# A change to a kernel

A Trainium2 kernel in raw Bass. Each change is traced through the code before it is run; then its result is given, and at the end why.

## The inputs

From the reference program:

~~~python
kernel_name = 'mk_conv_preact_d2_conv_nchw128_1a9ae1'
~~~

The reference program's inputs, by name, type and shape:

~~~text
x: float32 [16, 128, 64, 64]
L0_conv_g_pos: float32 [3, 128, 128, 3, 3]
L0_conv_g_neg: float32 [3, 128, 128, 3, 3]
L0_conv_bias: float32 [128]
L0_conv_input_factor: float32 []
L0_conv_output_factor: float32 []
L1_conv_Wq: float32 [64, 128]
L1_conv_Wk: float32 [64, 128]
L1_conv_Wv: float32 [64, 128]
L1_conv_B: float32 [64, 64]
L1_conv_Wm: float32 [128, 64]
~~~

## The kernel

This version passes the check below. Parts that the changes do not touch are left out, as marked.

~~~python
from contextlib import ExitStack
import concourse.bass as bass
from concourse import mybir
ALU = mybir.AluOpType
ACT = mybir.ActivationFunctionType
F32 = mybir.dt.float32
F16 = mybir.dt.float16
I16 = mybir.dt.int16
P = 128
B, H, W = 16, 64, 64
NP = 3
IC = 64
GROUP = 4
EPS = 1e-5
ROWS = 16
NG = H // ROWS
PX = ROWS * W
HALF = PX // 2
TILES = ROWS // 4
HPX = 2 * PX
HALVES = 2
STEPS = HALVES * NP
SLOTS = 6 * STEPS
RING = 4
# ... lines 25 to 40 stand in the diff
X_MOMENTS = 15
COMBINE = (20, 0)
DOUBLE = (17, 35)
RESIDUAL = (23, 8)
BIAS = (17, 32)
X1_STATS = (26, 31, 8, 9)
X1_SPREAD = 12
X1_GROUP = 15
LOW = (28, 33, 8, 11)
X1_MOMENTS = 15
LEVEL = (17, 19, 20, 24)
QUANTISE = (18, 20, 21, 25)
SQUARE = (19, 21, 24, 26)
CUBIC = (20, 22, 27, 33)
TRANSFORM = (26, 29, 3, 11)
HIGH = (30, 32, 6, 14)
LAST_ORDER = (("keys_values", 0), ("keys_values", 1), ("sums", 0), ("keys_values", 2), ("sums", 1),
              ("keys_values", 3), ("queries", 0), ("sums", 2), ("queries", 1), ("sums", 3), ("queries", 2),
              ("mix", 0), ("queries", 3), ("mix", 1), ("mix", 2), ("mix", 3))
LEVELS = 127.0
C = 0.6 / LEVELS
ALPHA = 0.1 * C * C
WSCALE = 64.0
STEP = 2.0 ** -8
CSCALE = 4.0
PRODUCTS = 6
KAPPA = C * 0.01 / STEP / CSCALE
CLIP = 16.0 / STEP
ROOT = (KAPPA * ALPHA) ** 0.5
def conv_layers_kernel(nc, x, g_pos, g_neg, bias, in_factor, out_factor, Wq, Wk, Wv, Bm, Wm, out):
    x_v = x.rearrange("b c h w -> c b (h w)")
    out_v = out.rearrange("b c h w -> c b (h w)")
    gp_v = g_pos.rearrange("i o c y x -> o i (c y x)")
    gn_v = g_neg.rearrange("i o c y x -> o i (c y x)")
    ctx = ExitStack()
    with ctx:
        def sb(name, shape, dt=F32):
            return ctx.enter_context(nc.sbuf_tensor(name, shape, dt))
        def sem(name):
            return ctx.enter_context(nc.semaphore(name))
        xr = [sb(f"xr{i}", [P, H * W]) for i in range(RING)]
        f = sb("f", [P, H + 2, W])
        T = sb("T", [P, 2, 3, H // 4, 2, W], F16)
        shared = sb("shared", [P, NP * 4 * 3 * P + 4 * 3 * P])
        y2 = [shared[:, k * PX:(k + 1) * PX] for k in range(2)]
        pieces = [shared[:, 4 * PX + k * HALF:4 * PX + (k + 1) * HALF] for k in range(4)]
        t32 = sb("t32", [P, 3, TILES, 2, W])
        WH = sb("WH", [P, NP, 3, PRODUCTS, P], F16)
        WL = sb("WL", [P, NP, 3, PRODUCTS, P], F16)
        q16 = [sb(f"q16{i}", [P, PX], I16) for i in range(2)]
        m2 = sb("m2", [P, 2, HALF])
# ... lines 92 to 158 left out
        last_pair = ctx.enter_context(nc.psum_tensor("L", [P, 2, HALF], F32))
        L = [last_pair[:, i, :] for i in range(2)]
# ... lines 161 to 171 left out
        consts_made = sem("consts_made")
# ... lines 173 to 218 left out
        passed = [sem("passed0"), sem("passed1")]
        totalled = [sem("totalled0"), sem("totalled1")]
        averaged = [sem("averaged0"), sem("averaged1")]
        spread = [sem("spread0"), sem("spread1")]
        grouped = [sem("grouped0"), sem("grouped1")]
        gstats = [sem("gstats0"), sem("gstats1")]
        gmean = [sem("gmean0"), sem("gmean1")]
        gvar = [sem("gvar0"), sem("gvar1")]
        pool_step = [sem("pool_step0"), sem("pool_step1")]
        scale_made = sem("scale_made")
        scale_ready = sem("scale_ready")
        z_scale = sem("z_scale")
        zf_ready = sem("zf_ready")
        z_made = sem("z_made")
        zl_ready = sem("zl_ready")
        zh_ready = sem("zh_ready")
        last_zf = sem("last_zf")
        last_zl = sem("last_zl")
        kv_ready = sem("kv_ready")
        exp_ready = sem("exp_ready")
        ekv_ready = sem("ekv_ready")
        nd_ready = sem("nd_ready")
        den_log = sem("den_log")
        guess_ready = sem("guess_ready")
        rec_ready = sem("rec_ready")
        refined = sem("refined")
        last_ratio = sem("last_ratio")
        q_ready = sem("q_ready")
        q_copied = sem("q_copied")
        weighted = sem("weighted")
        o_ready = sem("o_ready")
        mix_ready = sem("mix_ready")
        evicted = sem("evicted")
        y_added = [sem("y_added0"), sem("y_added1")]
        second_done = sem("second_done")
        def waits_apart(eng, *waits):
            values = [v if isinstance(v, int) else eng.to_reg(v) for _, v in waits]
            eng.wait_ge(consts_made, 1)
            for (s, _), v in zip(waits, values):
                eng.wait_ge(s, v)
        def turn_pair(n):
            return (A[0], A[1], last_pair)[min(n, 2)]
        def turned(n):
            return turn_pair(n)[:, :, :].rearrange("p a n -> p (a n)")[:, 0:PRODUCTS * P]
        def tap_weights(i):
            return gp[:, i * CK:(i + 1) * CK].rearrange("p (c y x) -> p x y c", y=3, x=3)
        PLACE = ((0, 0), (2, 0), (2, 1), (1, 0), (1, 1), (0, 1))
        block = ctx.enter_context(nc.Block())
        def f_rows(q):
            return f[:, 1 + q * ROWS:1 + (q + 1) * ROWS, :].rearrange("p r w -> p (r w)")
        def integers(q):
# ... lines 270 to 276 stand in the diff
            prev2, prev = images[:2]
            last = B - 1 if isinstance(p, int) and p >= B - 1 else None
            if prev2:
                table = TAIL if last and p - 2 == B - 2 else STEADY
                for k, at in enumerate(table[name]):
                    if at == slot + SLOTS:
                        return p - 2, 2, k
            if prev and (images[2] or not last):
                table = TAIL if last and p - 1 == B - 2 else STEADY
                for k, at in enumerate(table[name]):
                    if at == slot:
                        return p - 1, 3, k
            return None
        def phases(eng, phase):
            phase(0, 0, (False, False, True, True))
            phase(1, 1, (False, True, True, True))
            for p in range(2, 2 + RING):
                phase(p, p % RING, (True, True, True, True))
            with eng.Fori(2 + RING, B - 5, RING) as p:
                for k in range(RING):
                    phase(p + k, (2 + k) % RING, (True, True, True, True))
            phase(B - 2, (B - 2) % RING, (True, True, True, True))
            phase(B - 1, (B - 1) % RING, (True, True, True, False))
            phase(B, B % RING, (True, True, False, False))
        @block.sync
        def _(sp):
            def load(image, m, g):
                cols = slice(g * PX, (g + 1) * PX)
                sp.dma_start(xr[m][:, cols].rearrange("p (a n) -> p a n", a=1),
                             x_v[:, bass.ds(image, 1), cols]).then_inc(loaded[g], 16)
            def store(image, m, k):
                if isinstance(image, int) and image == B - 1:
                    sp.wait_ge(second_done, k + 1)
                else:
                    sp.wait_ge(y_added[k % 2], nth(image, 32, 16 * (k // 2) + 15))
                cols = slice(k * PX, (k + 1) * PX)
                sp.dma_start(out_v[:, bass.ds(image, 1), cols],
                             xr[m][:, cols].rearrange("p (a n) -> p a n", a=1)
                             ).then_inc(stored[k], 16)
            for g in range(NG):
                load(0, 0, g)
            for t, src in ((gp, gp_v), (gn, gn_v)):
                sp.dma_start(t[:, 0:CK], src[:, 0, :]).then_inc(g_loaded[0], 16)
            sp.dma_start(inf[:, :], in_factor.partition_broadcast(P)).then_inc(factors_loaded, 16)
            sp.dma_start(bcol[:, :], bias.rearrange("(c a) -> c a", a=1)).then_inc(factors_loaded, 16)
            sp.dma_start(outf[:, :], out_factor.partition_broadcast(P)).then_inc(factors_loaded, 16)
            for i in range(1, NP):
                sp.dma_start(gp[:, i * CK:(i + 1) * CK], gp_v[:, i, :]).then_inc(g_loaded[i], 16)
                sp.dma_start(gn[:, i * CK:(i + 1) * CK], gn_v[:, i, :]).then_inc(g_loaded[i], 16)
            sp.dma_start(wqk_in[0:IC, :], Wq).then_inc(small_loaded, 16)
            sp.dma_start(wqk_in[IC:P, :], Wk).then_inc(small_loaded, 16)
# ... lines 328 to 337 left out
            def phase(p, m, images):
# ... lines 339 to 342 left out
                if isinstance(p, int) and p == 0:
                    sp.wait_ge(w_turned, 9)
                    sp.wait_ge(sums_made, NP)
                if isinstance(p, int) and p == 1:
                    sp.wait_ge(w_diff, NP)
                    sp.wait_ge(small_turned, 1)
                if nxt and not (isinstance(p, int) and p + 2 >= B):
# ... lines 350 to 355 left out
                    store(p - 1, (m + 3) % RING, 0)
                if not cur:
                    for k in range(NG):
                        store(p - 1, (m + 3) % RING, k)
            phases(sp, phase)
            for k in range(NG):
                sp.wait_ge(stored[k], 16 * B)
        @block.tensor
        def _(pe):
            def turn_weights(i, y):
                if y == 0:
                    pe.wait_ge(sums_made, i + 1)
                d = tap_weights(i)
                n = i * 3 + y
                if n >= 3:
                    pe.wait_ge(w_done, n)
                bank = turned(n)
                for j in range(PRODUCTS):
                    src = d[:, 0 if j == 0 else 2, y, :] if j in (0, 5) else U[:, i, j - 1, y, :]
                    last = nc.tensor.matmul(bank[:, j * P:(j + 1) * P], src,
                                            (eye4 if j == 5 else ident)[:, :], start=True, stop=True)
                last.then_inc(w_turned, 1)
            def turn_small():
                pe.wait_ge(small_loaded, 16 * 7)
                pe.wait_ge(w_done, 9)
                nc.tensor.transpose(L[0][:, 0:P], wqk_in, ident[:, :])
                nc.tensor.transpose(L[0][:, P:P + IC], wv_in[0:IC, :], ident[0:IC, 0:IC])
                nc.tensor.transpose(L[1][:, 0:P], bm_in, ident[:, :])
                nc.tensor.transpose(L[1][:, P:2 * P], wm_in, ident[:, :]).then_inc(small_turned, 1)
            def taps(bank, plane, parity, h, j, fresh):
                pair, e = PLACE[j]
                tiles = slice(2 * h * TILES, 2 * (h + 1) * TILES)
                out = bank.rearrange("p (t w) -> p t w", w=W)
                for y, lo, hi in ((1, 0, W), (0, 1, W), (2, 0, W - 1)):
                    wh, wl = WH[:, plane, y, j, :], WL[:, plane, y, j, :]
                    th, tl = (T[:, part, pair, tiles, e, y - 1 + lo:y - 1 + hi] for part in range(2))
                    to = out[:, :, lo:hi]
                    nc.tensor.matmul(to, wh, th, start=fresh and y == 1, stop=False, skip_group_check=True)
                    nc.tensor.matmul(to, wh, tl, start=False, stop=False, skip_group_check=True)
                    done = nc.tensor.matmul(to, wl, th, start=False, stop=y == 2, skip_group_check=True)
                return done
            def others_read(p, slots, images):
                prev2, prev, cur, nxt = images
                for slot in slots:
                    if slot == X_GROUP and nxt:
                        pe.wait_ge(gvar[0], nth(p + 1, 1, 0))
                    if slot == X1_GROUP and prev:
                        pe.wait_ge(gvar[1], nth(p - 1, 1, 0))
                second_read(p, slots, images)
            def second_read(p, slots, images):
                for slot in slots:
# ... lines 407 to 413 stand in the diff
                prev2, prev, cur, nxt = images
                h, i = divmod(n, NP)
                if j == 2:
                    if i == 0:
                        pe.wait_ge(th_ready, nth(p, NP * NG, NP * (2 * h + 2) - 1))
                        pe.wait_ge(tl_ready, nth(p, NG, 2 * h + 1))
                    if not prev and h == 0:
                        pe.wait_ge(w_done, 3 * (i + 1))
                    if prev or n:
                        pe.wait_ge(m2_copied, nth(p, STEPS, n - 1))
                    if n:
                        others_read(p, range(6 * n - 6, 6 * n), images)
                    elif prev:
                        earlier = (not (isinstance(p, int) and p <= 2), prev2, True, True)
                        others_read(p - 1, range(SLOTS - 6, SLOTS), earlier)
                if j == 1 and (prev or n >= 2):
                    pe.wait_ge(rounded, nth(p, STEPS, n - 2))
                bank = (low_pair if j in (2, 4) else A[n % 2])[:, j // 3, :]
                done = taps(bank, i, parity, h, j, True)
                if j == 4:
                    done.then_inc(low_ready, 1)
                if j == 3:
                    done.then_inc(mid_ready, 1)
            def outer(p, parity, n, j):
                h, i = divmod(n, NP)
                if j == 0:
                    pe.wait_ge(mid_mixed, nth(p, STEPS, n))
                done = taps(A[n % 2][:, j // 5, :], i, parity, h, j, False)
                if j == 5:
                    done.then_inc(conv_ready, 1)
            def group_stats(which, image):
                pe.wait_ge(spread[which], nth(image, 1, 0))
                nc.tensor.matmul(low_pair[:, which, 0:GROUP + 1], gsum[:, :], gin[which][:, :],
                                 start=True, stop=True).then_inc(grouped[which], 1)
            def project(bank, cols, w, parts=range(3), crossed=False):
                high, low = (t[:, cols * IC:(cols + 1) * IC] for t in wqkv)
                for m in parts:
                    lhsT, rhs = ((high, zh[w]), (low, zh[w]), (high, zl[w]))[m]
                    for h in range(2):
                        src = rhs[:, h * HALF:(h + 1) * HALF]
                        out = bank[h * IC:(h + 1) * IC, :]
                        if crossed:
                            src = rhs.rearrange("p (r c n) -> p c r n", r=2, n=QUART)[:, h]
                            out = by_half(out)
                        last = nc.tensor.matmul(out, lhsT, src, start=m == 0, stop=m == 2, skip_group_check=True)
                return last
            def keys_values(image, k, w):
                pe.wait_ge(zh_ready, nth(image, NG, k))
                if isinstance(image, int) and image == 0 and k == 0:
# ... lines 463 to 468 stand in the diff
                    pe.wait_ge(last_zl, k // 2 + 1)
                elif isinstance(image, int) and image == B - 1:
                    pe.wait_ge(zl_ready, nth(image, 2 * NG, k))
                else:
                    pe.wait_ge(zl_ready, nth(image, 2 * NG, 2 * k + 1))
                project(banks[w][0], 1, w, (2,))
                project(banks[w][1], 2, w, (2,)).then_inc(kv_ready, 1)
            def numerator_denominator(image, k, w):
                waits_apart(pe, (ekv_ready, nth(image, NG, k)))
                for out, src in zip(sums[w], (ek[w], ekv[w])):
                    for c in range(2):
                        for r in range(2):
                            rows = slice(r * IC, (r + 1) * IC)
                            last = nc.tensor.matmul(out[c * IC:(c + 1) * IC, r, :], eb2[rows, rows],
                                                    src[rows, c * QUART:(c + 1) * QUART], start=True, stop=True)
                last.then_inc(nd_ready, 1)
            def queries():
                project(low_pair[:, 0, :], 0, 0, crossed=True).then_inc(q_ready, 1)
            def last_queries(k):
                pe.wait_ge(last_ratio, k + 1)
                project(banks[k][0], 0, k, crossed=True).then_inc(q_ready, 1)
            def mix(w, out):
                for part in range(2):
                    at = slice(part * QUART, (part + 1) * QUART)
                    for r in range(2):
                        rows = slice(r * IC, (r + 1) * IC)
                        for c in range(2):
                            cols = slice(c * IC, (c + 1) * IC)
                            last = nc.tensor.matmul(out[r][cols, at], wmf[rows, cols], rec[w][rows, at],
                                                    start=True, stop=True)
                last.then_inc(mix_ready, 1)
# ... lines 500 to 506 stand in the diff
                        others_read(p, range(6 * n, slot), images)
                    elif slot == 0:
                        pe.wait_ge(m2_copied, nth(p - 1, STEPS, STEPS - 1))
                        others_read(p - 1, range(SLOTS - 6, SLOTS), (True, True, True, False))
                    else:
                        others_read(p, range(slot), images)
                    if X_GROUP == slot and images[3]:
# ... lines 514 to 527 stand in the diff
                for slot in range(SLOTS):
                    n, place = divmod(slot, 6)
                    if cur and place < 4:
                        middle(p, m % 2, n, (2, 4, 1, 3)[place], images)
                    if place >= 4 and n == 0 and prev and cur:
                        outer(p - 1, 1 - m % 2, STEPS - 1, (0, 5)[place - 4])
                    if slot == 1 and not cur:
                        outer(p - 1, 1 - m % 2, STEPS - 1, 0)
                        outer(p - 1, 1 - m % 2, STEPS - 1, 5)
                    if place >= 4 and n > 0 and cur:
                        outer(p, m % 2, n - 1, (0, 5)[place - 4])
                    if not prev and slot in (2, 3, 4, 8, 9, 10):
                        turn_weights(1 + slot // 6, place - 2)
                    if not prev and slot == 13:
                        turn_small()
                    if slot == X_GROUP and nxt:
                        pe.wait_ge(m2_copied, nth(p, STEPS, n))
                        second_read(p, range(6 * n, slot), images)
                        group_stats(0, p + 1)
                    if slot == X1_GROUP and prev:
                        if cur:
                            pe.wait_ge(m2_copied, nth(p, STEPS, n))
                            second_read(p, range(6 * n, slot), images)
                        else:
                            second_read(p, range(slot), images)
                        group_stats(1, p - 1)
                    second_layer(p, slot, images)
                if not cur:
                    for stage, k in LAST_ORDER:
                        if stage == "keys_values":
                            keys_values(p - 1, k, k)
                        elif stage == "sums":
                            numerator_denominator(p - 1, k, k)
                        elif stage == "queries":
                            last_queries(k)
                        else:
                            pe.wait_ge(o_ready, nth(p - 1, NG, k))
                            mix(k, banks[k])
            pe.wait_ge(consts_made, 1)
            group_stats(0, 0)
            for y in range(3):
                turn_weights(0, y)
            phases(pe, phase)
        @block.scalar
        def _(act):
            def high_weights(i):
                for y in range(3):
                    n = 3 * i + y
                    act.wait_ge(w_turned, n + 1)
                    nc.scalar.copy(WH[:, i, y, :, :].rearrange("p j o -> p (j o)"), turned(n)).then_inc(w_high, 1)
            def small_weights():
# ... lines 579 to 585 left out
            def level(image, m, q):
# ... lines 587 to 589 left out
                if not (isinstance(image, int) and image == 0 and q < 2):
# ... lines 591 to 593 left out
            def cubic(image, q):
                b = q % 2
                act.wait_ge(quantised, nth(image, NG, q))
                if not (isinstance(image, int) and image == 0):
# ... lines 598 to 600 left out
            def rows_high(image, parity, g):
                act.wait_ge(t_ready, nth(image, NG, g))
                if not (isinstance(image, int) and image == 0):
# ... lines 604 to 626 left out
            def channel_stats(which, src, image, q, before):
                if q == 0:
                    if not (isinstance(image, int) and image == 0):
# ... lines 630 to 658 left out
                    act.wait_ge(minus_made, nth(p, STEPS, n - 1))
                nc.scalar.copy(m2[:, :, :], low_pair[:, :, :]).then_inc(m2_copied, 1)
            def adc_round(p, n, first):
                h, i = divmod(n, NP)
                act.wait_ge(conv_ready, nth(p, STEPS, n))
                if not first or h:
                    act.wait_ge(first_done if i else summed, nth(p, HALVES, h - 1))
                nc.scalar.copy(u[i].rearrange("p (t k c) -> p k t c", k=4, c=W)[:, 0:4:3],
                               A[n % 2][:, :, :].rearrange("p e (t w) -> p e t w", w=W)).then_inc(rounded, 1)
            def double(p, h):
                act.wait_ge(rounded, nth(p, STEPS, NP * h))
                act.wait_ge(inner_made, nth(p, STEPS, NP * h))
                nc.scalar.activation(u[0], u[0], ACT.Identity, scale=2.0).then_inc(doubled, 1)
            def add_bias(p, m, h):
                xh = xr[m][:, h * HPX:(h + 1) * HPX]
                nc.scalar.activation(xh, xh, ACT.Identity, bias=bcol[:, :]).then_inc(biased, 1)
            def z_high(image, m, k, w):
                if k == 0:
                    act.wait_ge(z_scale, nth(image, 1, 0))
                nc.scalar.activation(zh[w], xr[m][:, k * PX:(k + 1) * PX], ACT.Identity,
                                     bias=bi2[:, :], scale=rs[1][:, :]).then_inc(zh_ready, 1)
            def z_split(image, m, k):
                if k == 0:
                    act.wait_ge(z_scale, nth(image, 1, 0))
                if k or not (isinstance(image, int) and image == 0):
                    act.wait_ge(zl_ready, nth(image, 2 * NG, 2 * k - 1))
                nc.scalar.activation(z32[:, :], xr[m][:, k * PX:(k + 1) * PX], ACT.Identity,
                                     bias=bi2[:, :], scale=rs[1][:, :]).then_inc(z_made, 1)
                act.wait_ge(z_made, nth(image, NG, k))
                if k or not (isinstance(image, int) and image == 0):
                    act.wait_ge(q_ready, nth(image, NG, k - 1))
                nc.scalar.copy(zh[0], z32[:, :]).then_inc(zh_ready, 1)
            def exponent(image, k, w):
                act.wait_ge(kv_ready, nth(image, NG, k))
                nc.scalar.activation(ek[w], banks[w][0], ACT.Exp, scale=1.0 / WSCALE).then_inc(exp_ready, 1)
            def guess(image, k, w):
                act.wait_ge(nd_ready, nth(image, NG, k))
                nc.scalar.activation(by_half(ek[w]), sums[w][0], ACT.Ln).then_inc(den_log, 1)
                act.wait_ge(den_log, nth(image, NG, k))
                nc.scalar.activation(rec[w], ek[w], ACT.Exp, scale=-1.0).then_inc(guess_ready, 1)
            def copy_queries(image, k):
                act.wait_ge(q_ready, nth(image, NG, k))
                nc.scalar.copy(q32, low_pair[:, 0, :]).then_inc(q_copied, 1)
            def evict(image, k):
                act.wait_ge(mix_ready, nth(image, NG, k))
                if k >= 2 or not (isinstance(image, int) and image == 0):
                    act.wait_ge(y_added[k % 2], nth(image, 32, 16 * (k // 2) - 1))
                nc.scalar.activation(y2[k % 2].rearrange("p (r c n) -> p c r n", r=2, n=QUART),
                                     low_pair[:, :, :].rearrange("p c (r n) -> p c r n", r=2), ACT.Identity,
                                     scale=1.0 / WSCALE).then_inc(evicted, 1)
            def second_layer(p, m, slot, images):
# ... lines 710 to 722 stand in the diff
            def phase(p, m, images):
                prev2, prev, cur, nxt = images
                first = not prev
                before, two_before, after = (m + 3) % RING, (m + 2) % RING, (m + 1) % RING
                for slot in range(SLOTS):
                    n, place = divmod(slot, 6)
                    if first and slot == 0:
                        level(0, 0, 3)
                    if first and slot == 1:
                        cubic(0, 3)
                    if place == 0 and n < 2 and prev and cur:
                        adc_round(p - 1, STEPS - 2 + n, False)
                    if not cur and slot in (0, 2):
                        adc_round(p - 1, STEPS - 2 + slot // 2, False)
                    if place == 0 and n >= 2 and cur:
                        adc_round(p, n - 2, first)
                    if place == 2 and cur:
                        copy_m2(p, n, first)
                    second_layer(p, m, slot, images)
                    if first and slot in (3, 9):
                        high_weights(1 + slot // 9)
                    if first and slot == 14:
                        small_weights()
                    if nxt and slot in X_STATS:
                        q = X_STATS.index(slot)
                        stats_x(p + 1, after, q, (0, p + 1, q - 1) if q else (1, p - 1, 1) if prev else (0, p, 3))
                    if not cur and slot == X1_STATS[2]:
                        last_stats(before)
                    if prev and cur and slot in X1_STATS[2:]:
                        q = X1_STATS.index(slot)
                        stats_x1(p - 1, before, q,
                                 (1, p - 1, 2) if q == 3 else (0, p + 1, 3) if nxt else (1, p - 1, 1))
                    if cur and slot in X1_STATS[:2]:
                        q = X1_STATS.index(slot)
                        stats_x1(p, m, q, (1, p, 0) if q else (1, p - 1, 3) if prev else (0, p + 1, 3))
                    if cur and slot in DOUBLE:
                        double(p, DOUBLE.index(slot))
                    if cur and slot in BIAS:
                        add_bias(p, m, BIAS.index(slot))
                    if cur and slot in HIGH[2:]:
                        rows_high(p, m % 2, HIGH.index(slot))
                    if nxt and slot in LEVEL:
                        level(p + 1, after, LEVEL.index(slot))
                    if nxt and slot in SQUARE:
                        cubic(p + 1, SQUARE.index(slot))
                    if nxt and slot in HIGH[:2]:
                        rows_high(p + 1, 1 - m % 2, HIGH.index(slot))
                if not cur and prev:
                    z_high(p - 1, before, 0, 0)
                    z_high(p - 1, before, 1, 1)
# ... lines 773 to 780 left out
            act.wait_ge(consts_made, 1)
# ... lines 782 to 797 left out
        def _(dve):
# ... lines 799 to 876 left out
            def group_moments(which, image):
# ... lines 878 to 880 left out
                waits_apart(dve, (gstats[which], nth(image, 1, 0)))
# ... lines 882 to 893 left out
            def mixed(p, slot):
# ... lines 895 to 897 left out
                return () if isinstance(p, int) and p == 0 else (p - 1, STEPS - 1)
            def transform(image, g, mixed):
                dve.wait_ge(f_ready, nth(image, NG, min(g + 1, NG - 1)))
                if not (isinstance(image, int) and image == 0 and g == 0):
                    dve.wait_ge(th_ready, nth(image, NP * NG, NP * g - 1))
                    dve.wait_ge(tl_ready, nth(image, NG, g - 1))
                if mixed:
                    dve.wait_ge(mid_mixed, nth(mixed[0], STEPS, mixed[1]))
# ... lines 906 to 933 left out
            def mix_middle(p, n, images):
# ... lines 935 to 945 left out
                elif prev:
# ... lines 947 to 982 left out
                dve.wait_ge(inner_made, nth(p, STEPS, NP * h + 2))
                nc.vector.tensor_scalar(u[2], u[2], CLIP, -CLIP, ALU.min, ALU.max).then_inc(clipped_last, 1)
                dve.wait_ge(summed, nth(p, HALVES, h))
                dve.wait_ge(clipped_last, nth(p, HALVES, h))
                nc.vector.tensor_tensor(u[1], u[1], u[2], ALU.add).then_inc(combined, 1)
                dve.wait_ge(combined, nth(p, HALVES, h))
                dve.wait_ge(biased, nth(p, HALVES, h))
                nc.vector.scalar_tensor_tensor(out=xh, in0=u[1], scalar=fin[:, :], in1=xh, op0=ALU.mult, op1=ALU.add
                                               ).then_inc(first_done, 1)
            def last_residual(m):
                p, h = B - 1, 1
                dve.wait_ge(rounded, nth(p, STEPS, NP * h + 2))
                dve.wait_ge(inner_made, nth(p, STEPS, NP * h + 2))
                dve.wait_ge(summed, nth(p, HALVES, h))
                dve.wait_ge(biased, nth(p, HALVES, h))
                for c in range(2):
                    cols = slice(c * PX, (c + 1) * PX)
                    xh = xr[m][:, (2 + c) * PX:(3 + c) * PX]
                    nc.vector.tensor_scalar(u[2][:, cols], u[2][:, cols], CLIP, -CLIP, ALU.min, ALU.max
                                            ).then_inc(clipped_last if c else tail_part, 1)
                    if c:
                        dve.wait_ge(clipped_last, nth(p, HALVES, h))
                    else:
                        dve.wait_ge(tail_part, 1)
                    nc.vector.tensor_tensor(u[1][:, cols], u[1][:, cols], u[2][:, cols], ALU.add
                                            ).then_inc(combined if c else tail_part, 1)
                    if c:
                        dve.wait_ge(combined, nth(p, HALVES, h))
                    else:
                        dve.wait_ge(tail_part, 2)
                    nc.vector.scalar_tensor_tensor(out=xh, in0=u[1][:, cols], scalar=fin[:, :], in1=xh,
                                                   op0=ALU.mult, op1=ALU.add).then_inc(first_done if c else tail_part, 1)
            def last_sums(m):
                count = 1.0 * PX
                dve.wait_ge(first_done, HALVES * B)
                for h in range(2):
                    at = 3 * PX + h * HALF
                    nc.vector.bn_stats(hst[:, h, :], xr[m][:, at:at + HALF]).then_inc(tail_stats, 1)
                dve.wait_ge(tail_stats, 2)
                nc.vector.bn_aggr(hmv[:, :], hst[:, 0:2, :].rearrange("p a b -> p (a b)")).then_inc(tail_stats, 1)
                dve.wait_ge(tail_stats, 3)
                nc.vector.tensor_scalar(hch[:, :], hmv[:, 0:1], shift[1][:, :], None, ALU.add).then_inc(tail_stats, 1)
                dve.wait_ge(tail_stats, 4)
                nc.vector.tensor_scalar(moments[1][:, 0, 3:4], hch[:, :], count, None, ALU.mult).then_inc(tail_moments, 1)
                nc.vector.scalar_tensor_tensor(out=hmv[:, 0:1], in0=hch[:, :], scalar=hch[:, :], in1=hmv[:, 1:2],
                                               op0=ALU.mult, op1=ALU.add).then_inc(tail_stats, 1)
                dve.wait_ge(tail_stats, 5)
                nc.vector.tensor_scalar(moments[1][:, 1, 3:4], hmv[:, 0:1], count, None, ALU.mult).then_inc(tail_moments, 1)
                dve.wait_ge(tail_moments, 2)
            def weighted_values(image, k, w):
                dve.wait_ge(exp_ready, nth(image, NG, k))
                nc.vector.scalar_tensor_tensor(out=ekv[w], in0=banks[w][1], scalar=1.0 / WSCALE, in1=ek[w],
                                               op0=ALU.mult, op1=ALU.mult).then_inc(ekv_ready, 1)
            def ratio(image, k, w):
                dve.wait_ge(q_copied, nth(image, NG, k))
                nc.vector.tensor_tensor(sums[w][1], sums[w][1], by_half(q32), ALU.mult).then_inc(weighted, 1)
                dve.wait_ge(guess_ready, nth(image, NG, k))
                nc.vector.tensor_tensor(sums[w][0], sums[w][0], by_half(rec[w]), ALU.mult).then_inc(rec_ready, 1)
                dve.wait_ge(rec_ready, nth(image, NG, k))
                nc.vector.scalar_tensor_tensor(out=by_half(rec[w]), in0=sums[w][0], scalar=2.0, in1=by_half(rec[w]),
                                               op0=ALU.subtract, op1=ALU.mult).then_inc(refined, 1)
                dve.wait_ge(refined, nth(image, NG, k))
                dve.wait_ge(weighted, nth(image, NG, k))
                nc.vector.scalar_tensor_tensor(out=by_half(rec[w]), in0=sums[w][1], scalar=-1.0 / WSCALE,
                                               in1=by_half(rec[w]), op0=ALU.mult, op1=ALU.mult).then_inc(o_ready, 1)
            def last_ratio_of(k):
                image = B - 1
                dve.wait_ge(guess_ready, nth(image, NG, k))
                nc.vector.tensor_tensor(sums[k][0], sums[k][0], by_half(rec[k]), ALU.mult).then_inc(rec_ready, 1)
                dve.wait_ge(rec_ready, nth(image, NG, k))
                nc.vector.scalar_tensor_tensor(out=by_half(rec[k]), in0=sums[k][0], scalar=2.0, in1=by_half(rec[k]),
                                               op0=ALU.subtract, op1=ALU.mult).then_inc(refined, 1)
                dve.wait_ge(refined, nth(image, NG, k))
                nc.vector.tensor_tensor(by_half(rec[k]), sums[k][1], by_half(rec[k]), ALU.mult).then_inc(last_ratio, 1)
            def last_gate(k):
                dve.wait_ge(q_ready, nth(B - 1, NG, k))
                dve.wait_ge(last_ratio, k + 1)
                nc.vector.scalar_tensor_tensor(out=rec[k], in0=banks[k][0], scalar=-1.0 / WSCALE, in1=rec[k],
                                               op0=ALU.mult, op1=ALU.mult).then_inc(o_ready, 1)
            def second_residual(image, m, k, w):
                dve.wait_ge(mix_ready, nth(image, NG, k))
                for h in range(2):
                    xh = xr[m][:, k * PX:(k + 1) * PX].rearrange("p (r c n) -> p c r n", r=2, n=QUART)[:, h]
                    last = nc.vector.scalar_tensor_tensor(out=xh, in0=by_half(banks[w][h]), scalar=1.0 / WSCALE,
                                                          in1=xh, op0=ALU.mult, op1=ALU.add)
                last.then_inc(second_done, 1)
            def last_z_low(image, m, k):
                z32 = (t32[:, :, :, :, :].rearrange("p j t e w -> p (j t e w)")[:, 0:PX],
                       duo_flat[:, 0:PX])[k // 2]
                dve.wait_ge(z_scale, nth(image, 1, 0))
                nc.vector.tensor_scalar(z32, xr[m][:, k * PX:(k + 1) * PX], rs[1][:, :], bi2[:, :],
                                        ALU.mult, ALU.add).then_inc(last_zf, 1)
                dve.wait_ge(last_zf, k // 2 + 1)
                dve.wait_ge(zh_ready, nth(image, NG, k))
                nc.vector.tensor_tensor(zl[k], z32, zh[k], ALU.subtract).then_inc(last_zl, 1)
            def second_layer(p, m, slot, images):
                at = second("KV_DVE", p, slot, images)
                if at:
                    weighted_values(at[0], at[2], 0)
                at = second("SUMS_DVE", p, slot, images)
                if at:
                    ratio(at[0], at[2], 0)
            def phase(p, m, images):
                prev2, prev, cur, nxt = images
                first = not prev
                before, two_before = (m + 3) % RING, (m + 2) % RING
                for slot in range(SLOTS):
                    n, place = divmod(slot, 6)
# ... lines 1091 to 1105 left out
                    if cur and slot in TRANSFORM[2:]:
                        g = TRANSFORM.index(slot)
                        transform(p, g, mixed(p, slot))
# ... lines 1109 to 1129 left out
                    if nxt and slot in TRANSFORM[:2]:
                        transform(p + 1, TRANSFORM.index(slot), mixed(p, slot))
# ... lines 1132 to 1170 left out
        def _(pool):
# ... lines 1172 to 1187 left out
            nc.gpsimd.memset(mhalf[:, :], -0.5).then_inc(consts_made, 1)
            pool.wait_ge(consts_made, 1)
# ... lines 1190 to 1194 left out
            def inverse_std(which, image):
                s = pool_step[which]
                waits_apart(pool, (gvar[which], nth(image, 1, 0)))
# ... lines 1198 to 1200 left out
            def scale_x(image):
                inverse_std(0, image)
                pool.wait_ge(pool_step[0], nth(image, 2, 1))
                if not (isinstance(image, int) and image == 0):
# ... lines 1205 to 1208 left out
                waits_apart(pool, (scale_made, nth(image, 1, 0)))
                nc.gpsimd.tensor_scalar(bi1[:, :], gmv[0][:, 0:1], sc1[:, :], -1.0, ALU.mult, ALU.mult
                                        ).then_inc(scale_ready, 1)
            def scale_z(image):
                inverse_std(1, image)
                waits_apart(pool, (pool_step[1], nth(image, 2, 1)))
                nc.gpsimd.tensor_scalar(bi2[:, :], gmv[1][:, 0:1], rs[1][:, :], -1.0, ALU.mult, ALU.mult
                                        ).then_inc(z_scale, 1)
            def z_rest(image, k):
                for h in range(2):
                    cols = slice(h * HALF, (h + 1) * HALF)
                    waits_apart(pool, (zh_ready, nth(image, NG, k)))
                    nc.gpsimd.tensor_tensor(zl[0][:, cols], z32[:, cols], zh[0][:, cols], ALU.subtract
                                            ).then_inc(zl_ready, 1)
            def z_low(image, m, k, w):
                for h in range(2):
                    c = 2 * k + h
                    done = 2 * (k // 2) + h
                    if done == 0:
                        waits_apart(pool, (z_scale, nth(image, 1, 0)))
                    else:
                        waits_apart(pool, (zl_ready, nth(image, 2 * NG, done - 1)))
# ... lines 1231 to 1237 left out
            def rows_low(image, parity, g):
                for pair in range(3):
                    waits_apart(pool, (th_ready, nth(image, NP * NG, NP * g + pair)))
# ... lines 1241 to 1245 left out
            def add_mix(image, m, k):
                waits_apart(pool, (evicted, nth(image, NG, k)))
                nc.gpsimd.dma_start(xr[m][:, k * PX:(k + 1) * PX], y2[k % 2], accum_op=ALU.add
                                    ).then_inc(y_added[k % 2], 16)
            def second_layer(p, m, slot, images):
                at = second("Z_POOL", p, slot, images)
                if at:
                    z_rest(at[0], at[2])
                at = second("ADD_POOL", p, slot, images)
                if at:
                    add_mix(at[0], (m + at[1]) % RING, at[2])
            def phase(p, m, images):
                prev2, prev, cur, nxt = images
                before, two_before = (m + 3) % RING, (m + 2) % RING
                for slot in range(SLOTS):
# ... lines 1261 to 1298 left out
~~~

## The check

Each version is built for the chip and then run in the instruction-level simulator with its race detector on. The run must end, and the outputs must be finite and agree with the reference within bounds. A version can fail by a data race, a semaphore race, a deadlock, NaN or inf, wrong values, a read of memory that it has not written, or a refusal by the build. The simulator fills memory that was never written with NaN and refuses most reads of bytes that still belong to an earlier tile.

## Change 1, to the kernel above

~~~diff
--- before.py
+++ after.py
@@ -25,16 +25,16 @@
 KV_PE = (21, 32, 39, 45)
 SUMS_PE = (22, 33, 40, 46)
 KV_ACT = (21, 32, 39, 44)
-MIX_ACT = (32, 40, 44, 57)
 SUMS_ACT = (23, 34, 41, 45)
+MIX_ACT = SUMS_ACT[1:] + (59,)
 Z_ACT = (18, 25, 35, 41)
 KV_DVE = (22, 33, 40, 46)
 SUMS_DVE = (24, 35, 42, 49)
 Z_POOL = (18, 25, 35, 42)
-ADD_POOL = (35, 42, 49, 59)
-TAIL = {"KV_PE": (20, 26, 32, 36), "SUMS_PE": (22, 28, 34, 38), "MIX_PE": (26, 32, 36, 39),
-        "KV_ACT": (20, 26, 32, 36), "SUMS_ACT": (22, 28, 34, 43), "MIX_ACT": (26, 32, 36, 46), "Z_ACT": (18, 23, 29, 35),
-        "KV_DVE": (21, 27, 33, 36), "SUMS_DVE": (23, 29, 35, 44), "Z_POOL": (18, 23, 29, 35), "ADD_POOL": (27, 33, 37, 48)}
+ADD_POOL = (35, 42, 49, 60)
+TAIL = {"KV_PE": (20, 26, 32, 36), "SUMS_PE": (22, 28, 34, 38), "MIX_PE": (28, 34, 38, 39),
+        "KV_ACT": (20, 26, 32, 36), "SUMS_ACT": (22, 28, 34, 43), "MIX_ACT": (28, 34, 43, 46), "Z_ACT": (18, 23, 29, 35),
+        "KV_DVE": (21, 27, 33, 36), "SUMS_DVE": (23, 29, 35, 44), "Z_POOL": (18, 23, 29, 35), "ADD_POOL": (29, 35, 44, 48)}
 X_STATS = (0, 2, 4, 6)
 X_SPREAD = 9
 X_GROUP = 14
@@ -270,7 +270,7 @@
             return q16[q % 2][:, :].bitcast(F16)
         def nth(image, per_image, m, back=0):
             return image * per_image + (m + 1 - back * per_image)
-        STEADY = {"KV_PE": KV_PE, "SUMS_PE": SUMS_PE, "MIX_PE": KV_PE[1:] + (KV_PE[0] + SLOTS,),
+        STEADY = {"KV_PE": KV_PE, "SUMS_PE": SUMS_PE, "MIX_PE": SUMS_PE[1:] + (SUMS_PE[0] + SLOTS,),
                   "KV_ACT": KV_ACT, "SUMS_ACT": SUMS_ACT, "MIX_ACT": MIX_ACT, "Z_ACT": Z_ACT,
                   "KV_DVE": KV_DVE, "SUMS_DVE": SUMS_DVE, "Z_POOL": Z_POOL, "ADD_POOL": ADD_POOL}
         def second(name, p, slot, images):
@@ -407,7 +407,7 @@
                     at = second("MIX_PE", p, slot, images)
                     if at:
                         pe.wait_ge(evicted, nth(at[0], NG, at[2]))
-                    at = second("SUMS_PE", p, slot, images)
+                    at = second("KV_PE", p, slot, images)
                     if at:
                         pe.wait_ge(q_copied, nth(at[0], NG, at[2]))
             def middle(p, parity, n, j, images):
@@ -463,6 +463,8 @@
                     pe.wait_ge(small_done, 1)
                 if w:
                     pe.wait_ge(rounded, STEPS * B)
+                elif k or not (isinstance(image, int) and image == 0):
+                    pe.wait_ge(o_ready, nth(image, NG, k - 1))
                 project(banks[w][0], 1, w, (0, 1))
                 project(banks[w][1], 2, w, (0, 1))
                 if isinstance(image, int) and image == B - 1 and k % 2 == 0:
@@ -500,7 +502,7 @@
             def second_layer(p, slot, images):
                 n, place = divmod(slot, 6)
                 values, mixed, summed_up = (second(name, p, slot, images) for name in ("KV_PE", "MIX_PE", "SUMS_PE"))
-                if mixed or summed_up:
+                if values or mixed:
                     assert not images[2] or 2 <= place < 5
                     if images[2]:
                         pe.wait_ge(m2_copied, nth(p, STEPS, n))
@@ -514,14 +516,13 @@
                         pe.wait_ge(gvar[0], nth(p + 1, 1, 0))
                     if X1_GROUP == slot and images[1]:
                         pe.wait_ge(gvar[1], nth(p - 1, 1, 0))
-                if mixed:
-                    pe.wait_ge(o_ready, nth(mixed[0], NG, mixed[2]))
                 if values:
                     keys_values(values[0], values[2], 0)
+                    queries()
                 if mixed:
+                    waits_apart(pe, (o_ready, nth(mixed[0], NG, mixed[2])))
                     mix(0, (low_pair[:, 0, :], low_pair[:, 1, :]))
                 if summed_up:
-                    queries()
                     numerator_denominator(summed_up[0], summed_up[2], 0)
             def phase(p, m, images):
                 prev2, prev, cur, nxt = images
@@ -710,13 +711,13 @@
                 at = second("KV_ACT", p, slot, images)
                 if at:
                     exponent(at[0], at[2], 0)
+                    copy_queries(at[0], at[2])
                 at = second("MIX_ACT", p, slot, images)
                 if at:
                     evict(at[0], at[2])
                 at = second("SUMS_ACT", p, slot, images)
                 if at:
                     guess(at[0], at[2], 0)
-                    copy_queries(at[0], at[2])
                 at = second("Z_ACT", p, slot, images)
                 if at:
                     z_split(at[0], (m + at[1]) % RING, at[2])
~~~

### Trace

1. Hunks in order.
   - Constants: `MIX_ACT` becomes (34, 41, 45, 59). `ADD_POOL` ends in 60. TAIL `MIX_PE` becomes (28, 34, 38, 39), `MIX_ACT` (28, 34, 43, 46), `ADD_POOL` (29, 35, 44, 48).
   - `STEADY["MIX_PE"]` becomes `SUMS_PE[1:] + (SUMS_PE[0] + SLOTS,)`. With SLOTS = 36 that is (33, 40, 46, 58).
   - `second_read`: the `q_copied` wait is keyed on `KV_PE`.
   - `keys_values`: a new `o_ready` wait for w = 0.
   - PE `second_layer`: the guard is `values or mixed`, `queries()` follows `keys_values`, and the `o_ready` wait moves next to `mix`.
   - ACT `second_layer`: `copy_queries` moves to the `KV_ACT` slot. This touches `low_pair`, `q32`, `rec`, `y2`, `q_ready`, `q_copied`, `evicted`, `y_added`.

2. Places for the guard `assert not images[2] or 2 <= place < 5`. Steady KV slots 21, 32, 3, 9 have places 3, 2, 3, 3. Mix slots 33, 4, 10, 22 have places 3, 4, 4, 4. In TAIL, KV 20, 26, 32 have place 2, and mix 28, 34 have place 4. TAIL KV 36 and mix 38, 39 fall in p = 16, where `images[2]` is False. The assert holds everywhere.

3. Can `queries` overwrite `low_pair` before the m2 copy reads it? `middle` writes it at places 0 and 1. The guard now covers `values` and does `pe.wait_ge(m2_copied, nth(p, STEPS, n))`. At slot 21, n = 3, so it waits for the current copy. Sums alone skip the guard, but `numerator_denominator` writes `sums[w]`, not `low_pair`.

4. Every group with a KV now holds a mix after it: group 3 has 21 and 22, group 5 has 32 and 33, group 0 has 3 and 4, group 1 has 9 and 10. Does the mix overwrite the query product in bank 0 before ACT copies it? At slot 22 the call is `others_read(p, range(6 * n, slot), images)`, range 18..21. `second("KV_PE", ...)` matches at 21, giving `q_copied >= nth(p-1, 4, 0)`. The re-keyed line is what closes this. The next `middle` at place 0 reads the whole earlier group and waits for both `q_copied` and `evicted`. For the phase edge, range 30..35 finds KV 32 and MIX 33 of the previous phase.

5. `q32` is overwritten one stage earlier. Is `ratio(k)` finished with it? `copy_queries(k+1)` waits `q_ready`, incremented after `keys_values(k+1)`, whose new line waits `o_ready, nth(image, NG, k - 1)`, meaning the preceding k. For k = 0 of image 5 the value is 20, all of images 0 to 4. `ratio` waits `weighted` before the instruction that increments `o_ready`, so the `q32` read is over. Image 0, k = 0 has no earlier reader. The same wait protects `banks[0]` and `sums[0]`, should they share banks; their definitions are left out.

6. `rec[0]` now lives longer: `mix(k)` reads it at the slot of sums k+1. `guess(k+1)` writes `rec` after `nd_ready(k+1)`. On PE `mix` is issued before `numerator_denominator`, and the Trainium skill's TensorE page says matmuls complete in program order, so `nd_ready` covers the mix reads. In steady state ACT also runs `evict(k)` (34, 41, 45, 59) before `guess(k+1)` (34, 41, 45, 23 of the next image), waiting `mix_ready`. Exponent and `weighted_values` write `ek` and `ekv`. Whether those share bytes with `rec` or `q32` is in left-out lines.

7. `zh[0]` and `zl[0]`: `queries` follows all three parts of `keys_values`, whose last part waits `zl_ready`. `z_split(k+1)` waits `q_ready(k)` before `zh[0]`, and `z_rest` waits the resulting `zh_ready`. Both stay ordered.

8. The tightest steady cycle is group 1. ACT slot 8 does `copy_m2` first, then exponent and `copy_queries`, for PE slot 9. PE slot 9 waits `m2_copied`, already issued, and `o_ready(2)`, from DVE slot 6, which needs `q_copied(2)` at ACT 3 and guess 2 at ACT 5. ACT slot 9 then evicts k = 2, waiting PE slot 10. That PE slot needs `mid_mixed(p, 0)` in `outer`, `q_copied(3)` from ACT slot 8, and `o_ready(2)`. The `guess(3)` at the same ACT slot also needs `nd_ready` from PE slot 10, so the ACT-PE edge existed already. No cycle closes.

9. `y2`: `evict` k waits `y_added` of k-2. k = 3 (slot 59) follows the k = 1 add at 42. k = 1 of the next image (41) follows the add at 60, which is slot 24 of an earlier phase. k = 0 at 34 follows the previous k = 2 add at 13. Each add comes after its evict: 34/35, 41/42, 45/49, 59/60. `second` returns back 2 for 60, so `(m + 2) % RING` names image p-2.

10. Steady to TAIL, p = 15. Image 13's mix 3 is at slot 22 and its evict at 23. Image 14 has KV 0 at 20, sums 0 at PE 22 and guess 0 at ACT 22. Guess now comes before the evict on ACT. Does it destroy `rec` under the mix? It waits `nd_ready` of image 14, issued after mix(13, 3) on PE, so in-order completion closes it. KV(14, 0) waits `o_ready >= 56`, from DVE slot 13. At slot 22 the scan 18..21 finds KV 20 and waits its `q_copied`, given at ACT 20. The evict at 23 precedes PE slot 24.

11. p = 16. PE slot 0: KV 3 and queries, after the last `m2_copied` and range 30..35. ACT slot 0 copies them. PE slot 2: mix 2 waits `q_copied(3)` and `o_ready(2)`, then sums 3. PE slot 3: `others_read(p, range(3))` demands `evicted(2)`, which ACT gives only at slot 7. Does ACT reach 7 without PE slot 3? Its rounds at slots 0 and 2 need the outer taps of PE slot 1. At 7 it evicts 2, then guesses 3, using PE slot 2. DVE slot 8 gives `o_ready(3)`, PE runs mix 3, and ACT evicts at 10. `y_added` for k = 0 and 1 was set by adds at 29 and 35. It ends.

12. Final stage. `keys_values(15, 0, 0)` takes the new wait at 60, image 14 complete. Larger w keeps `rounded`. `group_stats(1, 15)` at slot 15 scans range(15) and waits `q_copied` and both evictions. `z_high` follows `evict` and `copy_queries` on ACT. The k = 2 add of image 14 moves from 37 to 44, still before k = 3 at 48. Any last-image view over `y2[0]` is in lines left out.

13. `waits_apart(pe, ...)` computes the register first and then waits, as it already does for `ekv_ready`. The dynamic wait in `keys_values` has the same form as others there. Operands, shapes and engines are unchanged, so no new legality question arises.

14. Weighing: no fault was met. The riskiest new access is the mix writing `low_pair` one slot after the queries, closed by `second("KV_PE", ...)` with `q_copied`. Second is `copy_queries` over `q32`, closed by the new `o_ready` wait. The remainder is unseen aliasing of `q32`, `rec` and `y2`. The forecast is a pass.

Verdict before the run: it passes the check (chance of passing: 84 in 100).

### Result

The version failed with a data race.

~~~text
PsumBankConflict: PSUM bank conflict (core 0): DVE READ(L) and the earlier Activation READ(L) both use PSUM bank 6, partitions 0-31, and nothing orders them: the earlier instruction is Activation instruction #148 and engine DVE is only synchronized with Activation instructions through #142.
Prior Instruction I-7568 : ACT Activation wait:S[nd_ready]>=2 out=[dt.float32@shared_set+4096:[[6144, 128], [1, 512]]] in=[dt.float32@L_set:[[1024, 128], [512, 2], [1, 256]], 0, 1, 0] func=ActivationFunctionType.Ln  update:S[den_log]++1
Current Instruction I-10404 : DVE TensorTensor wait:S[q_copied]>=2 out=[dt.float32@L_set+256:[[1024, 128], [512, 2], [1, 256]]] in=[dt.float32@L_set+256:[[1024, 128], [512, 2], [1, 256]], dt.float32@shared_set+5632:[[6144, 128], [1, 512]]] op=AluOpType.mult  update:S[weighted]++1
~~~

## Trying a fix

The DVE multiply in `ratio` (`q_copied` >= 2) and ACT's `Ln` in `guess` (`nd_ready` >= 2) both touch bank 6, partitions 0-31. Their operands are `L_set+256` and `L_set`, each `[512, 2], [1, 256]`, so the sums are halves of the same banks. DVE knows ACT only through #142; the `Ln` is #148. Before the change ACT ran `guess` and then `copy_queries`, so `q_copied` also covered `Ln` and, through it, `nd_ready`. Moving `copy_queries` to the `KV_ACT` slot removed both guarantees. The multiply needs an order after `Ln` and PE's sums. `guess_ready` gives both, since `guess` waits `nd_ready` and `den_log` first. `ratio` already waits for it one instruction later; moving it up adds no semaphore. `last_ratio_of` already waits for it first.

~~~diff
--- before.py
+++ after.py
@@ -1037,6 +1037,6 @@
             def ratio(image, k, w):
                 dve.wait_ge(q_copied, nth(image, NG, k))
+                dve.wait_ge(guess_ready, nth(image, NG, k))
                 nc.vector.tensor_tensor(sums[w][1], sums[w][1], by_half(q32), ALU.mult).then_inc(weighted, 1)
-                dve.wait_ge(guess_ready, nth(image, NG, k))
                 nc.vector.tensor_tensor(sums[w][0], sums[w][0], by_half(rec[w]), ALU.mult).then_inc(rec_ready, 1)
                 dve.wait_ge(rec_ready, nth(image, NG, k))
~~~

With `guess_ready` awaited first, the multiply follows the `Ln` read of bank 6 and the matmuls behind `nd_ready`. No deadlock is added: only the multiply stood before that wait, and its `weighted` increment is awaited by DVE alone. Counts and memory stay as they were. The next `keys_values` waits `o_ready`, which follows `ratio`, so later increments stay ordered. What remains is a second fault hidden by the first, in the tail slots or left-out lines; that seems unlikely. Chance of passing: 86 in 100.

The patched version passed the check.

The run confirms that the earlier `guess_ready` wait orders this pair and that no hidden fault follows under the check; the patched version was not run on a chip. The patch cures the fault but adds more order than needed: the multiply now also waits for the `Exp` in `guess`, as it did before the change. A `den_log` wait in the same place would order it after `Ln` and, through the `nd_ready` wait before `Ln`, after PE's sums, but not after the `Exp`. The moved `copy_queries` stays.

## Why change 1 failed

The PSUM page of the Trainium skill gives the rule: two engines on one bank and quadrant at once raise `PSUM_COLLISION`, reads against reads and disjoint columns included, with wrong data likely. A chip could be harmed whenever the two accesses overlap in time; that harm was not run here. Before the change, ACT's program order and the `den_log` wait inside `guess` protected these lines. The message names only the pair of reads, but the printed lines show a second loss: PE issues `queries()` before `numerator_denominator`, and on ACT `copy_queries` no longer follows `guess`, so `q_copied` alone no longer tells DVE that the sums it multiplies have been written.

The trace in hindsight. No step took up the moved `copy_queries` from the side of `ratio`'s first instruction. Step 5 came nearest. It says "`ratio` waits `weighted` before the instruction that increments `o_ready`, so the `q32` read is over", which is true but protects only `q32` against the next copy. It never asked what else the `q_copied` wait had carried while the copy stood after `guess`. `numerator_denominator` and `guess` show that `sums[w]` is a numerator and denominator pair, so a shared bank was the question to put. The lines that place `sums[0]` in `L` are left out, and the message supplies that; the missing order after PE's sums could be read from the printed code.

Step 14's "no fault was met" falls with this, and so does its claim that the remainder is unseen aliasing of `q32`, `rec` and `y2`, since the fault lay in `sums[w]`. Step 11 has a wrong detail that does not change its conclusion: the round at ACT slot 0 needs the outer taps that PE issued at the end of the previous phase, and only the round at slot 2 needs those of PE slot 1. Steps 6 and 9 hold, and the patched version passed without touching what they rest on.

To carry over. When an instruction that increments a semaphore is moved ahead of others on its engine, list every waiter on that semaphore and check which earlier reads, writes and waits it had covered by position. In PSUM, count any two accesses by different engines to one bank and quadrant as a conflict, read against read included.
